# A change to a kernel

A Trainium2 kernel in raw Bass. Each change is traced through the code before it is run; then its result is given, and at the end why.

## The inputs

The reference program's inputs, by name, type and shape:

~~~text
L0_attn_x: float32 [1, 1024, 256]
L0_attn_Wq: float32 [16, 256, 16]
L0_attn_bq: float32 [16, 16]
L0_attn_Wk: float32 [16, 256, 16]
L0_attn_bk: float32 [16, 16]
L0_attn_Wv: float32 [16, 256, 16]
L0_attn_bv: float32 [16, 16]
L0_attn_Wo: float32 [256, 256]
L0_attn_bo: float32 [256]
L0_ffn_router_w: float32 [32, 256]
L0_ffn_router_b: float32 [32]
L0_ffn_gate_w: float32 [32, 192, 256]
L0_ffn_up_w: float32 [32, 192, 256]
L0_ffn_down_w: float32 [32, 256, 192]
L0_ffn_shared_gate_w: float32 [192, 256]
L0_ffn_shared_up_w: float32 [192, 256]
L0_ffn_shared_down_w: float32 [256, 192]
L1_attn_wq: float32 [256, 256]
L1_attn_wk: float32 [256, 256]
L1_attn_wv: float32 [256, 256]
L1_attn_wo: float32 [256, 256]
L1_ffn_w_norm: float32 [256]
L1_ffn_w_router: float32 [256, 32]
L1_ffn_w_gate: float32 [32, 256, 176]
L1_ffn_w_up: float32 [32, 256, 176]
L1_ffn_w_down: float32 [32, 176, 256]
L1_ffn_sw_gate: float32 [256, 704]
L1_ffn_sw_up: float32 [256, 704]
L1_ffn_sw_down: float32 [704, 256]
L1_ffn_w_shared_gate: float32 [256, 1]
~~~

## The kernel

This version passes the check below. Parts that the changes do not touch are left out, as marked.

~~~python
import numpy as np
import concourse.bass as bass
from concourse import mybir
from contextlib import ExitStack
F32 = mybir.dt.float32
BF16 = mybir.dt.bfloat16
I32 = mybir.dt.int32
U32 = mybir.dt.uint32
ALU = mybir.AluOpType
ACT = mybir.ActivationFunctionType
AX = mybir.AxisListType
P = 128
T = 1024
NT = T // P
D = 256
KD = D // P
H = 16
DH = D // H
HG = 4
NG = H // HG
CH = 512
NC = T // CH
TPC = CH // P
E = 32
K = 4
SCALE = DH ** -0.5
LN_EPS = 1e-5
RMS_EPS = 1e-6
BIG = 1.0e30
SKIP = float(1 << 20)
CAP = 128
PARTS = 3
Q_PARTS = ((0, 3, 0), (3, 3, 1), (6, 1, 2))
K_PARTS = ((0, 3), (3, 3), (6, 1))
NPROD = 7
KQ = NPROD * DH
NSH = 2
KX = KQ + NSH
ONES_AT = KQ // 32 * 32
INTER = (192, 176)
SHARED = (192, 704)
HALF = P // 2
FULL = 1
SFULL = tuple(w // P for w in SHARED)
UPC = 2 * FULL + 1
EW = KD * UPC * P + D
TILES = (64, 32)
E0 = (0, TILES[0])
R0 = (0, TILES[0] // 4)
NR = (E, E + 1)
SLOT_TILES = ((0, 2), (2, NT))
RING = 4
SLOTS_AT = D
GATES_AT = D + K
TOKEN_AT = D + 2 * K
W = TOKEN_AT + 1
def exp_steps():
    return [(c, b) for c in range(NC) for b in range(TPC * (c + 1))]
STEPS = exp_steps()
NSTEP = len(STEPS)
def max_units():
    units = []
    for i in range(NT):
        if i >= TPC:
            units += [(0, i, hh, 1, 0, CH) for hh in range(HG)]
        w = (i % TPC + 1) * P
        n = {1: 4, 2: 2, 3: 1, 4: 1}[w // P]
        units += [(1, i, hh, n, (i // TPC) * CH, w) for hh in range(0, HG, n)]
    return units
MAX_UNITS = max_units()
NMAX = len(MAX_UNITS)
RB = 3
PB = 3
def schedule():
    out = [("max", 0, u) for u in range(NMAX)] + [("rows", 0, c) for c in range(NC)]
    last = NG * NSTEP
    for st in range(last + 2):
        g, s = divmod(st, NSTEP)
        more = [("max", g + 1, u) for u in range(NMAX)][4 * s:4 * s + 4] if g + 1 < NG else []
        if g + 1 < NG and s == NSTEP - 2:
            more += [("rows", g + 1, c) for c in range(NC)]
        if s == TPC + 3 and g < NG:
            more.append(("turn", NC * g))
        if s == 3 and 0 < g < NG:
            more.append(("turn", NC * g - 1))
        for p in range(2):
            if st < last:
                out.append(("score", st, p))
            out += more[:1]
            more = more[1:]
        if st >= 2:
            out.append(("weigh", st - 2))
        out += more
    return out + [("turn", NC * NG - 1)]
SCHEDULE = schedule()
UNITS = [x for x in SCHEDULE if x[0] in ("max", "rows", "turn")]
UNIT_NO = {x: n for n, x in enumerate(UNITS)}
EMPTIED = [sum(y[0] != "rows" for y in UNITS[:n + 1]) for n in range(len(UNITS))]
ROWS_DONE = [sum(y[0] == "rows" for y in UNITS[:n + 1]) for n in range(len(UNITS))]
DIAGONAL = [b >= TPC * c for c, b in STEPS]
def masked_steps(st):
    g, s = divmod(st, NSTEP)
    return g * sum(DIAGONAL) + sum(DIAGONAL[:s + 1])
NORMS = (("attention0a", TPC), ("attention0b", TPC), ("output0", NT), ("experts0", TPC), ("sum0", NT),
         ("attention1", TPC), ("output1", NT), ("experts1", NT), ("sum1", NT))
SCALED = {name: n + 1 for n, (name, _) in enumerate(NORMS)}
NORMED = {name: sum(t for _, t in NORMS[:n]) for n, (name, _) in enumerate(NORMS)}
DVE_PARTS = ((0, 0), (0, 1))
POOL_PARTS = ((1, 0), (1, 1))
TURNS = tuple(f"{x}{L}" for L in range(2) for x in ("a", "y", "f"))
def turned(tag):
    return KD * TURNS.index(tag)
class Chain:
    def __init__(self, eng, sem):
        self.eng, self.sem, self.n = eng, sem, 0
    def step(self, ins):
        self.n += 1
        ins.then_inc(self.sem, 1)
    def wait(self, back=0):
        self.eng.wait_ge(self.sem, self.n - back)
    def link(self, ins):
        self.step(ins)
        self.wait()
def build(nc, a, out):
    ctx = ExitStack()
    with ctx:
        sems = {}
        def S(name):
            if name not in sems:
                sems[name] = ctx.enter_context(nc.semaphore(name))
            return sems[name]
        def left(L, m, j, part):
            who, those = ("pool", POOL_PARTS) if (m, j) in POOL_PARTS else ("dve", DVE_PARTS)
            return S(f"left{part}_{who}"), len(those) * L + those.index((m, j)) + 1
        def take_part(eng, L, m, j, part):
            eng.wait_ge(S(f"parts_p{part}_{L}"), 2 * m + j + 1)
            q = qkf[:, j, m, :]
            eng.tensor_tensor(q if part == 1 else parts[:, j, m, 2, :], q, parts[:, j, m, part - 1, :], ALU.subtract)\
               .then_inc(left(L, m, j, part)[0], 1)
        def sb(name, shape, dt=F32):
            return ctx.enter_context(nc.sbuf_tensor(name, shape, dt))
        qk_parts = [nc.dram_tensor(f"qk_parts{L}", (2, PARTS, DH, H, T), BF16).ap() for L in range(2)]
        slot_rows = [nc.dram_tensor(f"slot_rows{L}", (TILES[L] * P, W), F32).ap() for L in range(2)]
        acc = [[nc.dram_tensor(f"acc{L}_{x}", (T + P, D), F32).ap() for x in range(2)] for L in range(2)]
        xres = sb("xres", [P, NT, D])
        xn = sb("xn", [P, NT, W])
        xT = sb("xT", [P, KD, T])
        hb = sb("hb", [P, NT, D])
        identf = sb("identf", [P, P])
        identb = sb("identb", [P, P], BF16)
        mask_q = sb("mask_q", [P, P], BF16)
        before = sb("before", [P, P], BF16)
        ones = sb("ones", [P, P], BF16)
        stats = sb("stats", [P, NT, 6])
        mv = sb("mv", [P, NT, 2])
        rstd = sb("rstd", [P, NT])
        shift = sb("shift", [P, NT])
        ones_row = sb("ones_row", [1, P])
        msq = sb("msq", [P, NT])
        rs_half = sb("rs_half", [P, NT])
        rs_sq = sb("rs_sq", [P, NT])
        w_qkv = sb("w_qkv", [P, 3, KD, D])
        w_o = sb("w_o", [P, KD, D])
        bias_qk = sb("bias_qk", [P, 2, KD])
        bias_v = sb("bias_v", [P, D])
        bias_o = sb("bias_o", [P, D])
        cos_t = sb("cos_t", [P, T])
        sin_t = sb("sin_t", [P, T])
        V = sb("V", [P, NT, H, 32])
        w_sgu = sb("w_sgu", [P, KD, 2 * SHARED[1]])
        w_sdn = sb("w_sdn", [P, SFULL[1] + 1, D])
        w_rt = sb("w_rt", [P, KD, E + 1])
        b_rt = sb("b_rt", [P, E])
        w_nm = sb("w_nm", [P, D])
        QA = sb("QA", [P, H, T], BF16)
        KA = sb("KA", [P, H, T], BF16)
        X = sb("X", [P, 10240])
        qkf = X[:, 0:4096].rearrange("p (a m t) -> p a m t", a=2, m=KD)
        parts = X[:, 4096:10240].bitcast(BF16).rearrange("p (a m r t) -> p a m r t", a=2, m=KD, r=PARTS)
        probs = X[:, 0:PB * 2048].rearrange("p (n h t) -> p n h t", n=PB, h=HG)
        pv_sb = X[:, PB * 2048:PB * 2048 + 1024].rearrange("p (n t) -> p n t", n=2)
        y = X[:, PB * 2048 + 1024:PB * 2048 + 3072].rearrange("p (t n) -> p t n", t=NT)
        swapped = V[:, :, :, :].rearrange("p a b c -> p (a b c)")[:, 0:2 * T].rearrange("p (a t) -> p a t", a=2)
        by_cos = V[:, :, :, :].rearrange("p a b c -> p (a b c)")[:, 2 * T:4 * T].rearrange("p (a t) -> p a t", a=2)
        rden = sb("rden", [P, 2, TPC, HG])
        mx = sb("mx", [P, 2, NT, HG])
        nb = sb("nb", [P, NT, NSH, HG], BF16)
        mT = sb("mT", [NSH * HG, T], BF16)
        acts = QA[:, :, :].rearrange("p h t -> p (h t)").bitcast(F32)
        KAf = KA[:, :, :].rearrange("p h t -> p (h t)").bitcast(F32)
        rows = X[:, 0:RING * W].rearrange("p (r n) -> p r n", r=RING)
        rowsT = X[:, 1088:1600].rearrange("p (r k n) -> p r k n", r=2, k=KD)
        eact = X[:, 1600:2112].rearrange("p (r n) -> p r n", r=2)
# ... lines 194 to 234 left out
        ps = ctx.enter_context(nc.psum_tensor("ps", [P, 8, CH], F32))
        block = ctx.enter_context(nc.Block())
        @block.sync
        def _(sp):
# ... lines 239 to 242 left out
            def attention_weights(L):
                sp.dma_start(w_qkv[:, :, :, :], a[f"qkv{L}"].rearrange("a (k p) n -> p a k n", p=P))\
                  .then_inc(S(f"w_qkv{L}"), 16)
            def output_weights(L):
                sp.dma_start(w_o[:, :, :], a[f"wo{L}"].rearrange("(k p) n -> p k n", p=P)).then_inc(S(f"w_o{L}"), 16)
            def row_of(dst, name, sem):
                n = dst.shape[1]
                sp.dma_start(dst[:, :], a[name].rearrange("(o n) -> o n", o=1).broadcast_to([P, n])).then_inc(sem, 16)
            def expert_constants(L):
                n, f = (2 * SFULL[L] + 1) * P, SFULL[L]
                sp.dma_start(w_rt[:, :, 0:NR[L]], a[f"router{L}"].rearrange("(k p) n -> p k n", p=P))\
                  .then_inc(S(f"w_router{L}"), 16)
                sp.dma_start(w_sgu[:, :, 0:n], a[f"sgu{L}"]).then_inc(S(f"w_shared{L}"), 16)
                sp.dma_start(w_sdn[:, 0:f, :], a[f"sdn{L}"][0:f * P, :].rearrange("(c p) n -> p c n", p=P))\
                  .then_inc(S(f"w_shared{L}"), 16)
                sp.dma_start(w_sdn[0:SHARED[L] - f * P, f, :], a[f"sdn{L}"][f * P:SHARED[L], :])\
                  .then_inc(S(f"w_shared{L}"), 16)
            def empty_slots(L, i):
                sp.dma_start(slot_rows[L][i * P:(i + 8) * P, :].rearrange("(t p) d -> p t d", p=P),
                             empty[:, :].rearrange("p (o d) -> p o d", o=1).broadcast_to([P, 8, W]))\
                  .then_inc(S(f"slots_empty{L}"), 16)
            def zero_sums(L):
                sp.dma_start(acc[L][0][T:T + P, :], empty[:, 0:D]).then_inc(S(f"acc_start{L}"), 16)
                sp.dma_start(acc[L][1].rearrange("(t p) d -> p t d", p=P),
                             empty[:, 0:D].rearrange("p (o d) -> p o d", o=1).broadcast_to([P, NT + 1, D]))\
                  .then_inc(S(f"acc_start{L}"), 16)
# ... lines 269 to 271 left out
            for L in range(2):
# ... lines 273 to 275 left out
                for m in range(KD):
# ... lines 277 to 287 left out
                    for g in range(2 * m, 2 * m + 2):
                        hs = slice(HG * g, HG * (g + 1))
                        for r, n, part in Q_PARTS:
                            src = qk_parts[L][0, part:part + 1, :, hs, :].rearrange("o d h t -> o d (h t)")
                            sp.dma_start(QA[DH * r:DH * (r + n), hs, :].rearrange("p h t -> p (h t)"),
                                         src.broadcast_to([n, DH, HG * T])).then_inc(S(f"qa_rows{L}_{g}"), 16)
                        for r, n in K_PARTS:
                            src = qk_parts[L][1, 0:n, :, hs, :].rearrange("r d h t -> (r d) (h t)")
                            sp.dma_start(KA[DH * r:DH * (r + n), hs, :].rearrange("p h t -> p (h t)"), src)\
                              .then_inc(S(f"qa_rows{L}_{g}"), 16)
                if L == 0:
                    row_of(bias_o, "bo", S("bias_o"))
                    row_of(b_rt, "router_b", S("bias_o"))
                    row_of(w_nm, "w_norm", S("bias_o"))
                    sp.dma_start(cos_t[:, :], a["cos"]).then_inc(S("rope"), 16)
                    sp.dma_start(sin_t[:, :], a["sin"]).then_inc(S("rope"), 16)
                    expert_constants(0)
                    sp.wait_ge(S("empty"), 1)
                output_weights(L)
                for g in range(NG):
                    sp.wait_ge(S(f"maxT{L}"), NC * (g + 1))
                    for j in range(NSH):
                        sp.dma_start(QA[KQ + j:KQ + j + 1, HG * g:HG * (g + 1), :], mT[HG * j:HG * (j + 1), :])\
                          .then_inc(S(f"max_rows{L}"), 16)
                    if L == 0:
                        for i in range(16 * g, 16 * g + 16, 8):
                            empty_slots(0, i)
                        empty_slots(1, 8 * g)
                if L == 0:
                    zero_sums(0)
                    zero_sums(1)
                rest = INTER[L] - P
                def weights_in(r, e):
                    sp.dma_start(w_ex[:, r, :], a[f"ex{L}"][bass.ds(e, 1)].rearrange("o p n -> (o p) n"))\
                      .then_inc(S(f"w_ex_{r}"), 16)
                    sp.dma_start(w_rest[0:rest, r, :], a[f"dn{L}"][bass.ds(e, 1)].rearrange("o p n -> (o p) n"))\
                      .then_inc(S(f"w_rest_{r}"), 16)
                def experts_of(i):
                    if L == 1:
                        return [i + r for r in range(RING)]
                    return [sp.value_load(texp_i[0:1, bass.ds(i + r, 1)], min_val=0, max_val=E - 1)
                            for r in range(RING)]
# ... lines 330 to 342 left out
                for n in range(NC):
                    for x, dst in enumerate((shout, sum_odd)):
                        sp.dma_start(dst[:, n * TPC:(n + 1) * TPC, :],
                                     acc[L][x][n * CH:(n + 1) * CH, :].rearrange("(t p) d -> p t d", p=P))\
                          .then_inc(S(f"sums_in{L}_{n}"), 16)
                if L == 0:
# ... lines 349 to 355 left out
        def _(pool):
# ... lines 357 to 389 left out
            for L in range(2):
# ... lines 391 to 414 left out
                for st in range(NG * NSTEP):
# ... lines 416 to 421 left out
                    pool.affine_select(out=block_p, in_=block_p, compare_op=ALU.is_ge, fill=0.0, base=0,
                                       pattern=[[0, HG], [1, P]], channel_multiplier=-1).then_inc(S(f"masked{L}"), 1)
                pool.wait_ge(S(f"slots_empty{L}"), 16 * TILES[L] // 8)
                for i in range(NT):
# ... lines 426 to 434 left out
                def add_rows(blk, r):
                    i = blk * RING + r
                    pool.wait_ge(S("e_sb"), E0[L] + i + 1)
                    pool.tensor_tensor(pause[:, r:r + 1], empty[:, 0:1], empty[:, 1:2], ALU.add).then_inc(S("e_seen"), 1)
                    pool.wait_ge(S(f"acc_start{L}"), 16 * 3)
                    pool.indirect_dma_start(
                        out=acc[L][r % 2], out_offset=bass.IndirectOffsetOnAxis(ap=token[:, r:r + 1], axis=0),
                        in_=erows[:, r % 2, :], in_offset=None,
                        compute_op=ALU.add).then_inc(S(f"added_{r % 2}"), 16)
                for r in range(RING):
                    add_rows(0, r)
# ... lines 446 to 449 left out
        def _(pe):
            pe.wait_ge(S("consts"), 1)
            def turn_out(tag, n):
                return S("xT_act" if n == 0 else "xT_dve"), turned(tag) + KD
            def transposes(tag, src, ready):
                for n in range(NC):
                    pe.wait_ge(*ready[n])
                    for k in range(KD):
                        for i in range(TPC):
                            mm = pe.transpose(ps[:, KD * n + k, i * P:(i + 1) * P],
                                              src[:, TPC * n + i, k * P:(k + 1) * P], identf[:, :])
                        mm.then_inc(S("turned"), 1)
            for L in range(2):
# ... lines 463 to 467 left out
                for m in range(KD):
                    for j in range(2):
                        for n in range(NC):
# ... lines 471 to 474 left out
                            for k in range(KD):
                                mm = pe.matmul(ps[:, 4 + u % 4, :], w_qkv[:, j, k, m * P:(m + 1) * P],
                                               xT[:, k, n * CH:(n + 1) * CH], start=(k == 0), stop=(k == KD - 1))
                            mm.then_inc(S(f"qk_ps{L}"), 1)
                            u += 1
                if L == 0:
                    pe.wait_ge(S("bias_qkv"), 32)
                for i in range(NT):
                    pe.wait_ge(S(f"qk_sb{L}"), 5 + i // 2)
                    dst = ps[:, 4 + i // 2, i % 2 * D:(i % 2 + 1) * D]
                    for k in range(KD):
                        mm = pe.matmul(dst, xT[:, k, i * P:(i + 1) * P], w_qkv[:, 2, k, :],
                                       start=(k == 0), stop=(k == KD - 1 and L == 1))
                    if L == 0:
                        mm = pe.matmul(dst, ones_row[:, :], bias_v[0:1, :], start=False, stop=True)
                    mm.then_inc(S(f"v_ps{L}"), 1)
                def unit(x):
                    n = UNIT_NO[x]
                    bank = n % RB
                    if n >= RB:
                        if UNITS[n - RB][0] == "rows":
                            pe.wait_ge(S(f"maxT{L}"), ROWS_DONE[n - RB])
                        else:
                            pe.wait_ge(S(f"unit_out{L}"), EMPTIED[n - RB])
                    if x[0] == "max":
                        _, g, u = x
                        _, i, h0, nh, s0, w = MAX_UNITS[u]
                        for j in range(nh):
                            h = HG * g + h0 + j
                            diag = s0 + w == (i + 1) * P
                            mm = pe.matmul(ps[:, bank, j * w:(j + 1) * w], QA[0:KQ, h, i * P:(i + 1) * P],
                                           KA[0:KQ, h, s0:s0 + w], start=True, stop=not diag)
                            if diag:
                                mm = pe.matmul(ps[:, bank, (j + 1) * w - P:(j + 1) * w], identb[:, :], mask_q[:, :],
                                               start=False, stop=True)
                    elif x[0] == "rows":
                        _, g, c = x
                        pe.wait_ge(S(f"neg_max{L}"), g + 1)
                        for i in range(TPC):
                            mm = pe.matmul(ps[0:NSH * HG, bank, i * P:(i + 1) * P],
                                           nb[:, TPC * c + i, :, :].rearrange("p a h -> p (a h)"), identb[:, :],
                                           start=True, stop=True)
                    else:
                        pe.wait_ge(S(f"pv_sb{L}"), x[1] + 1)
                        for i in range(TPC):
                            mm = pe.transpose(ps[:, bank, i * P:(i + 1) * P], pv_sb[:, x[1] % 2, i * P:(i + 1) * P],
                                              identf[:, :])
                    mm.then_inc(S(f"unit{L}"), 1)
                def scores(st, p):
                    g, s = divmod(st, NSTEP)
                    c, b = STEPS[s]
                    off = max(0, b * P - c * CH)
                    if s == 0 and p == 0:
                        pe.wait_ge(S(f"max_rows{L}"), 16 * NSH * (g + 1))
                    if st >= 1:
                        pe.wait_ge(S(f"exp{L}"), 2 * st + p - 1)
                    for x in range(2):
                        h = HG * g + 2 * p + x
                        mm = pe.matmul(ps[:, 4 + 2 * p + x, off:CH], KA[0:KX, h, b * P:(b + 1) * P],
                                       QA[0:KX, h, c * CH + off:(c + 1) * CH], start=True, stop=True)
                    mm.then_inc(S(f"sc{L}"), 1)
                def weigh(st):
                    g, s = divmod(st, NSTEP)
                    c, b = STEPS[s]
                    off = max(0, b * P - c * CH)
                    n = NC * g + c
                    pe.wait_ge(S(f"exp{L}"), 2 * st + 2)
                    if DIAGONAL[s]:
                        pe.wait_ge(S(f"masked{L}"), masked_steps(st))
                    if b == 0 and n >= 1:
                        pe.wait_ge(S(f"pv_sb{L}"), n)
                    for x in range(HG):
                        mm = pe.matmul(ps[32 * x:32 * x + 32, RB, off:CH], V[:, b, HG * g + x, :],
                                       probs[:, st % PB, x, off:CH], start=(b == 0), stop=(b == TPC * (c + 1) - 1))
                    mm.then_inc(S(f"pv{L}"), 1)
                for x in SCHEDULE:
                    if x[0] == "max" and x[2] == 0:
                        pe.wait_ge(S(f"qa_rows{L}_{x[1]}"), 16 * (len(Q_PARTS) + len(K_PARTS)))
                    if x == ("score", 0, 0):
                        pe.wait_ge(S(f"v_sb{L}"), NT)
                        pe.wait_ge(S(f"v_pad{L}"), 1)
                        pe.wait_ge(S(f"k_ones{L}"), 1)
                    if x[0] == "score":
                        scores(*x[1:])
                    elif x[0] == "weigh":
                        weigh(x[1])
                    else:
# ... lines 562 to 564 left out
                pe.wait_ge(S(f"w_o{L}"), 16)
                pe.wait_ge(S(f"exp{L}"), 2 * NSTEP * NG)
                if L == 0:
                    pe.wait_ge(S("bias_o"), 48)
# ... lines 569 to 593 left out
                def shared_up(u):
                    n, j = divmod(u, nsc)
                    if u >= 2:
                        pe.wait_ge(S(f"s_act{L}"), u - 1)
                    for x in range(2 if j < SFULL[L] else 1):
                        col = (x * SFULL[L] + j if j < SFULL[L] else 2 * SFULL[L]) * P
                        for k in range(KD):
                            mm = pe.matmul(ps[:, 2 * (u % 2) + x, :], w_sgu[:, k, col:col + P],
                                           xT[:, k, n * CH:(n + 1) * CH], start=(k == 0), stop=(k == KD - 1))
                    mm.then_inc(S(f"s_gu{L}"), 1)
# ... lines 604 to 633 left out
                def e_transpose(blk, r, first):
                    i = blk * RING + r
                    pe.wait_ge(S(f"rows_{r}"), 16 * (R0[L] + blk + 1))
                    if not (first and r < 2):
                        pe.wait_ge(S("rowsT"), E0[L] + i - 1)
                    for k in range(KD):
                        mm = pe.transpose(ps[:, r % 2, k * P:(k + 1) * P], rows[:, r, k * P:(k + 1) * P], identf[:, :])
                    mm.then_inc(S("e_tr"), 1)
                def e_up(blk, r, first):
                    i = blk * RING + r
                    pe.wait_ge(S("rowsT"), E0[L] + i + 1)
                    pe.wait_ge(S(f"w_ex_{r}"), 16 * (R0[L] + blk + 1))
                    if not (first and r < 2):
                        pe.wait_ge(S("e_act"), 2 * (E0[L] + i - 1))
                    for m in range(UPC):
                        for k in range(KD):
                            col = (k * UPC + m) * P
                            mm = pe.matmul(ps[:, 2 + r % 2, m * P:(m + 1) * P], w_ex[:, r, col:col + P],
                                           rowsT[:, r % 2, k, :], start=(k == 0), stop=(k == KD - 1))
                    mm.then_inc(S("e_up"), 1)
                def e_down(blk, r, first):
                    i = blk * RING + r
                    pe.wait_ge(S("e_act"), 2 * (E0[L] + i) + 2)
                    pe.wait_ge(S(f"w_rest_{r}"), 16 * (R0[L] + blk + 1))
                    if not (first and r < 2):
                        pe.wait_ge(S("e_sb"), E0[L] + i - 1)
                    pe.matmul(ps[:, 4 + r % 2, 0:D], eact[:, r % 2, 0:P], w_ex[:, r, KD * UPC * P:EW],
                              start=True, stop=False)
                    mm = pe.matmul(ps[:, 4 + r % 2, 0:D], eact[0:erest, r % 2, P:2 * P], w_rest[0:erest, r, :],
                                   start=False, stop=True)
                    mm.then_inc(S("e_down"), 1)
                def e_block(blk, first, last):
                    for r in range(RING):
                        if not (last and r == RING - 1):
                            e_transpose(blk + (r + 1) // RING, (r + 1) % RING, first and r + 1 < RING)
                        e_up(blk, r, first)
                        if not (first and r == 0):
                            e_down(blk + (-1 if r == 0 else 0), (r - 1) % RING, first)
# ... lines 672 to 681 left out
        def _(act):
            for L in range(2):
                def xT_copy(tag):
                    for k in range(KD):
                        act.wait_ge(S("turned"), NC * turned(tag) + k + 1)
                        nc.scalar.activation(xT[:, k, 0:CH], ps[:, k, :], ACT.Copy).then_inc(S("xT_act"), 1)
                def norm(i, dst, src):
                    nc.scalar.activation(dst, src, ACT.Identity, bias=shift[:, i:i + 1], scale=rstd[:, i:i + 1])\
                      .then_inc(S("normed"), 1)
# ... lines 691 to 699 left out
                for m in range(KD):
                    for j in range(2):
                        for n in range(NC):
# ... lines 703 to 708 left out
                            else:
                                nc.scalar.activation(dst, ps[:, 4 + u % 4, :], ACT.Copy).then_inc(S(f"qk_sb{L}"), 1)
                    for part in range(2):
                        for j in range(2):
                            n = 2 * m + j
                            if part == 0 and L == 0:
                                act.wait_ge(S(f"qk_sb{L}"), (n + 1) * NC)
                            if part == 0 and L == 1:
                                act.wait_ge(S("roped"), n + 1)
                            if part == 1:
# ... lines 719 to 729 left out
                def exps(st, p):
                    c, b = STEPS[st % NSTEP]
                    off = max(0, b * P - c * CH)
                    act.wait_ge(S(f"sc{L}"), 2 * st + p + 1)
                    if p == 0 and st >= PB:
                        act.wait_ge(S(f"pv{L}"), st - PB + 1)
                    nc.scalar.activation(probs[:, st % PB, 2 * p:2 * p + 2, off:CH], ps[:, 4 + 2 * p:6 + 2 * p, off:CH],
                                         ACT.Exp, scale=SCALE).then_inc(S(f"exp{L}"), 1)
                def pv_copy(n):
                    g, c = divmod(n, NC)
                    act.wait_ge(S(f"pv{L}"), NSTEP * g + (TPC if c == 0 else NSTEP))
                    if n >= 2:
                        act.wait_ge(S(f"unit{L}"), UNIT_NO[("turn", n - 2)] + 1)
                    nc.scalar.activation(pv_sb[:, n % 2, :], ps[:, RB, :], ACT.Copy).then_inc(S(f"pv_sb{L}"), 1)
                for x in SCHEDULE:
                    if x[0] == "score":
                        exps(*x[1:])
                    elif x[0] == "rows":
                        _, g, c = x
                        act.wait_ge(S(f"unit{L}"), UNIT_NO[x] + 1)
                        if g >= 1:
                            act.wait_ge(S(f"max_rows{L}"), 16 * NSH * g)
                        nc.scalar.activation(mT[:, c * CH:(c + 1) * CH], ps[0:NSH * HG, UNIT_NO[x] % RB, :],
                                             ACT.Copy).then_inc(S(f"maxT{L}"), 1)
                    elif x[0] == "weigh":
                        g, s = divmod(x[1], NSTEP)
                        if s in (TPC - 1, NSTEP - 1):
                            pv_copy(NC * g + (s == NSTEP - 1))
                xT_copy(f"y{L}")
                act.wait_ge(S("scaled"), SCALED[f"output{L}"])
                for i in range(NT):
                    norm(i, hb[:, i, :], ps[:, 4 + i // 2, i % 2 * D:(i % 2 + 1) * D])
                act.wait_ge(S("scaled"), SCALED[f"experts{L}"])
                for i in range(TPC if L == 0 else NT):
                    norm(i, xn[:, i, 0:D] if L == 0 else hb[:, i, :], xres[:, i, :])
                xT_copy(f"f{L}")
                srest, erest = SHARED[L] - SFULL[L] * P, INTER[L] - P
                nsc = SFULL[L] + 1
                act.wait_ge(S(f"less_top{L}"), 1 + L)
                nc.scalar.activation(gate[:, :, :], gate[:, :, :], ACT.Exp).then_inc(S(f"gate_exp{L}"), 1)
# ... lines 770 to 786 left out
                def e_tile(blk, r, first):
                    i = blk * RING + r
                    act.wait_ge(S("e_tr"), E0[L] + i + 1)
                    if not (first and r < 2):
                        act.wait_ge(S("e_up"), E0[L] + i - 1)
                    nc.scalar.activation(rowsT[:, r % 2, :, :].rearrange("p k n -> p (k n)"),
                                         ps[:, r % 2, 0:D], ACT.Copy).then_inc(S("rowsT"), 1)
                def e_silu(blk, r, first):
                    i = blk * RING + r
                    act.wait_ge(S("e_up"), E0[L] + i + 1)
                    if not (first and r < 2):
                        act.wait_ge(S("e_act"), 2 * (E0[L] + i - 1))
                    nc.scalar.activation(esilu[:, r % 2, 0:P], ps[:, 2 + r % 2, 0:P], ACT.Silu).then_inc(S("e_silu"), 1)
                    nc.scalar.activation(esilu[HALF:HALF + erest, r % 2, P:2 * P], ps[0:erest, 2 + r % 2, 2 * P:3 * P],
                                         ACT.Silu).then_inc(S("e_silu"), 1)
                def rows_in(blk, r):
                    act.dma_start(rows[:, r, :], slot_rows[L][bass.ds((blk * RING + r) * P, P), :])\
                       .then_inc(S(f"rows_{r}"), 16)
                def e_block(blk, first, last):
                    for r in range(RING):
                        if not (last and r == RING - 1):
                            e_tile(blk + (r + 1) // RING, (r + 1) % RING, first and r + 1 < RING)
                        e_silu(blk, r, first)
                        if not last:
                            act.wait_ge(S("e_tr"), E0[L] + blk * RING + r + 1)
                            act.wait_ge(S("e_pick"), 2 * (E0[L] + blk * RING + r) + 2)
                            rows_in(blk + 1, r)
# ... lines 814 to 816 left out
                for r in range(RING):
                    rows_in(0, r)
                e_tile(0, 0, True)
                e_block(0, True, False)
                with act.Fori(1, TILES[L] // RING - 1) as blk:
                    e_block(blk, False, False)
                e_block(TILES[L] // RING - 1, False, True)
                act.wait_ge(S("scaled"), SCALED[f"sum{L}"])
                for i in range(NT):
                    norm(i, shout[:, i, :], shout[:, i, :])
        @block.vector
        def _(dve):
            ch = Chain(dve, S("dve_own"))
            v = nc.vector
            def inv_sqrt(dst, src, eps, t0, t1):
                y, half, sq = dst[:, t0:t1], rs_half[:, t0:t1], rs_sq[:, t0:t1]
                ch.link(v.tensor_scalar(half, src, eps, None, ALU.add))
                ch.link(v.tensor_scalar(y.bitcast(I32), half.bitcast(I32), -0.5, float(0x5F3759DF), ALU.mult, ALU.add))
                ch.link(v.tensor_scalar(half, half, -0.5, None, ALU.mult))
                for _ in range(3):
                    ch.link(v.tensor_tensor(sq, y, y, ALU.mult))
                    ch.link(v.tensor_tensor(sq, sq, half, ALU.mult))
                    ch.link(v.scalar_tensor_tensor(y, sq, 1.5, y, ALU.add, ALU.mult))
            def scales(t0, t1):
                ch.wait()
                for i in range(t0, t1):
                    ch.step(v.bn_aggr(mv[:, i, :], stats[:, i, :]))
                ch.wait()
                inv_sqrt(rstd, mv[:, t0:t1, 1], LN_EPS, t0, t1)
                v.scalar_tensor_tensor(shift[:, t0:t1], mv[:, t0:t1, 0], -1.0, rstd[:, t0:t1], ALU.mult, ALU.mult)\
                 .then_inc(S("scaled"), 1)
            def add_normed(stage, src, last=False):
                for i in range(NT):
                    dve.wait_ge(S("normed"), NORMED[stage] + i + 1)
                    ins = v.tensor_tensor(xres[:, i, :], xres[:, i, :], src[:, i, :], ALU.add)
                    if last:
                        ins.then_inc(S("final"), 1)
                        continue
                    ch.step(ins)
                    if i >= 1:
                        ch.wait(back=1 if i == 1 else 2)
                        ch.step(v.bn_stats(stats[:, i - 1, :], xres[:, i - 1, :]))
                if not last:
                    ch.wait(back=1)
                    ch.step(v.bn_stats(stats[:, NT - 1, :], xres[:, NT - 1, :]))
                    scales(0, NT)
            def norm_second_half():
                for i in range(TPC, NT):
                    v.tensor_scalar(xn[:, i, 0:D], xres[:, i, :], mv[:, i, 0:1], rstd[:, i:i + 1],
                                    ALU.subtract, ALU.mult).then_inc(S("normed_dve"), 1)
            def xT_copy(tag):
                for k in range(KD):
                    dve.wait_ge(S("turned"), NC * turned(tag) + KD + k + 1)
                    v.tensor_copy(xT[:, k, CH:T], ps[:, KD + k, :]).then_inc(S("xT_dve"), 1)
            halves = (list(range(0, TPC)), list(range(TPC, NT)))
            for L in range(2):
                for n in range(NC if L == 0 else 0):
                    dve.wait_ge(S(f"x_in{n}"), 16)
                    for i in halves[n]:
                        ch.step(v.bn_stats(stats[:, i, :], xres[:, i, :]))
                    scales(TPC * n, TPC * (n + 1))
                if L == 1:
                    norm_second_half()
                xT_copy(f"a{L}")
                for m in range(KD):
                    for j in range(2 if L == 1 else 0):
# ... lines 883 to 888 left out
                        ch.link(v.stream_shuffle(swapped[:, j, :], q, swap))
                        ch.link(v.tensor_tensor(swapped[:, j, :], swapped[:, j, :], sin_t[:, :], ALU.mult))
                        dve.wait_ge(S("by_cos"), n + 1)
                        v.tensor_tensor(q, by_cos[:, j, :], swapped[:, j, :], ALU.add).then_inc(S("roped"), 1)
                    for part in (1, 2):
                        for j in range(2):
                            if (m, j) in DVE_PARTS:
                                take_part(dve, L, m, j, part)
                for x in UNITS:
                    n = UNIT_NO[x]
                    if x[0] == "rows":
                        continue
                    dve.wait_ge(S(f"unit{L}"), n + 1)
                    if x[0] == "max":
                        _, g, u = x
                        part, i, h0, nh, _, w = MAX_UNITS[u]
                        v.tensor_reduce(mx[:, part, i, h0:h0 + nh],
                                        ps[:, n % RB, 0:nh * w].rearrange("p (h w) -> p h w", h=nh), AX.X, ALU.max)\
                         .then_inc(S(f"unit_out{L}"), 1)
                        if u == NMAX - 1:
                            dve.wait_ge(S(f"unit_out{L}"), EMPTIED[n])
                            ch.link(v.tensor_tensor(mx[:, 1, TPC:NT, :], mx[:, 1, TPC:NT, :], mx[:, 0, TPC:NT, :],
                                                    ALU.max))
                            ch.link(v.tensor_scalar(nb[:, :, 0, :], mx[:, 1, :, :], -1.0, None, ALU.mult))
                            v.scalar_tensor_tensor(nb[:, :, 1, :], mx[:, 1, :, :], -1.0, nb[:, :, 0, :],
                                                   ALU.mult, ALU.subtract).then_inc(S(f"neg_max{L}"), 1)
                    else:
                        g, c = divmod(x[1], NC)
                        t = ps[:, n % RB, :].rearrange("p (i h d) -> p i h d", i=TPC, h=HG)
                        ch.link(v.reciprocal(rden[:, c, :, :], t[:, :, :, DH]))
                        v.tensor_tensor(
                            y[:, TPC * c:TPC * (c + 1), HG * DH * g:HG * DH * (g + 1)].rearrange(
                                "p i (h d) -> p i h d", h=HG),
                            t[:, :, :, 0:DH],
                            rden[:, c, :, :].rearrange("p i (h o) -> p i h o", o=1).broadcast_to([P, TPC, HG, DH]),
                            ALU.mult).then_inc(S(f"unit_out{L}"), 1)
                xT_copy(f"y{L}")
                for i in range(NT):
                    dve.wait_ge(S(f"attn_proj{L}"), i // 2 * 2 + 2)
                    ch.step(v.bn_stats(stats[:, i, :], ps[:, 4 + i // 2, i % 2 * D:(i % 2 + 1) * D]))
                scales(0, NT)
                add_normed(f"output{L}", hb)
                if L == 0:
                    norm_second_half()
                if L == 1:
                    dve.wait_ge(S("scaled"), SCALED["experts1"])
                    ch.link(v.tensor_tensor(msq[:, :], rstd[:, :], rstd[:, :], ALU.mult))
                    ch.link(v.tensor_tensor(msq[:, :], msq[:, :], mv[:, :, 1], ALU.mult))
                    inv_sqrt(msq, msq[:, :], RMS_EPS, 0, NT)
                    for i in range(NT):
                        dve.wait_ge(S("normed"), NORMED["experts1"] + i + 1)
                        v.scalar_tensor_tensor(xn[:, i, 0:D], hb[:, i, :], msq[:, i:i + 1], w_nm[:, :],
                                               ALU.mult, ALU.mult).then_inc(S("xn_f1"), 1)
                xT_copy(f"f{L}")
                if L == 0:
                    dve.wait_ge(S("bias_o"), 48)
                for n, tiles in enumerate(halves):
                    t0, t1 = tiles[0], tiles[-1] + 1
                    dve.wait_ge(S(f"logits_ps{L}"), n + 1)
                    lps = ps[:, 4 + n, 0:TPC * NR[L]].rearrange("p (t e) -> p t e", t=TPC)
# ... lines 949 to 969 left out
                    with nc.allow_low_precision(reason="zeros and ones"):
                        v.tensor_reduce(picked[:, t0:t1, :], onehot[:, t0:t1].rearrange("p t k e -> p t e k"), AX.X,
                                        ALU.add).then_inc(S(f"picked{L}"), 1)
                srest, erest = SHARED[L] - SFULL[L] * P, INTER[L] - P
                nsc = SFULL[L] + 1
                actv = acts[:, 0:nsc * T].rearrange("p (c t) -> p c t", c=nsc)
                def shared_mult(u):
                    n, j = divmod(u, nsc)
                    dve.wait_ge(S(f"s_silu{L}"), u + 1)
                    if j < SFULL[L]:
                        ins = v.tensor_tensor(actv[:, j, n * CH:(n + 1) * CH], ps[:, 2 * (u % 2) + 1, :],
                                              ssilu[:, u % 2, :], ALU.mult)
                    else:
                        up = slice(HALF, HALF + srest)
                        ins = v.tensor_tensor(actv[0:srest, j, n * CH:(n + 1) * CH], ps[up, 2 * (u % 2), :],
                                              ssilu[up, u % 2, :], ALU.mult)
                    ins.then_inc(S(f"s_act{L}"), 1)
                if L == 0:
# ... lines 988 to 991 left out
                    v.tensor_scalar(upto_n[:, :], upto[:, :, :].rearrange("p a e -> p (a e)"), ntile[:, 0:1], None,
                                    ALU.mult).then_inc(S("upto_n"), 1)
                else:
                    v.tensor_tensor(gall[:, :, :], lg[:, :, 0:E], top[:, :, 0:1].broadcast_to([P, NT, E]),
# ... lines 996 to 1025 left out
                for t0, t1 in SLOT_TILES:
# ... lines 1027 to 1031 left out
                    v.tensor_copy(slot_i[:, t0 * K:t1 * K], slot[:, t0:t1, :].rearrange("p t k -> p (t k)"))\
                     .then_inc(S(f"slot_no{L}"), 1)
                    v.tensor_copy(xn[:, t0:t1, SLOTS_AT:GATES_AT], slot[:, t0:t1, :]).then_inc(S(f"slot_no{L}"), 1)
                ch.step(v.tensor_copy(own[:, :], own_first[:, :]))
                if L == 0:
# ... lines 1037 to 1040 left out
                    ch.link(v.tensor_reduce(texp, m3, AX.X, ALU.add))
                    v.tensor_scalar(texp_i[:, :], texp, float(E - 1), None, ALU.min).then_inc(S("tile_expert"), 1)
                for u in range(2 if L == 1 else 0, nsc * NC):
                    shared_mult(u)
                if L == 1:
                    for i in range(NT):
                        dve.wait_ge(S("sh_down1"), i + 1)
                        v.scalar_tensor_tensor(shout[:, i, :], ps[:, 6 + i % 2, 0:D], sgate[:, i:i + 1], hb[:, i, :],
                                               ALU.mult, ALU.add).then_inc(S("sh_sb1"), 1)
                def e_pick(blk, r, first):
                    i = blk * RING + r
                    dve.wait_ge(S(f"rows_{r}"), 16 * (R0[L] + blk + 1))
                    if not (first and L == 0):
                        dve.wait_ge(S(f"added_{r % 2}"), 16 * (E0[L] // 2 + 2 * blk + r // 2 - 1))
                        dve.wait_ge(S("e_seen"), E0[L] + i - RING + 1)
                    v.scalar_tensor_tensor(mine[:, r, :], rows[:, r, SLOTS_AT:GATES_AT], own[:, r:r + 1],
                                           rows[:, r, GATES_AT:TOKEN_AT], ALU.is_equal, ALU.mult).then_inc(S("e_pick"), 1)
                    v.tensor_copy(token[:, r:r + 1], rows[:, r, TOKEN_AT:W].bitcast(I32)).then_inc(S("e_pick"), 1)
                def e_gate(blk, r):
                    i = blk * RING + r
                    dve.wait_ge(S("e_pick"), 2 * (E0[L] + i) + 2)
                    v.tensor_reduce(egate[:, r:r + 1], mine[:, r, :], AX.X, ALU.add).then_inc(S("e_gate"), 1)
                def e_mult(blk, r, first):
                    i = blk * RING + r
                    dve.wait_ge(S("e_silu"), 2 * (E0[L] + i) + 2)
                    if not (first and r < 2):
                        dve.wait_ge(S("e_down"), E0[L] + i - 1)
                    v.tensor_tensor(eact[:, r % 2, 0:P], ps[:, 2 + r % 2, P:2 * P], esilu[:, r % 2, 0:P], ALU.mult)\
                     .then_inc(S("e_act"), 1)
                    up = slice(HALF, HALF + erest)
                    v.tensor_tensor(eact[0:erest, r % 2, P:2 * P], ps[up, 2 + r % 2, 2 * P:3 * P],
                                    esilu[up, r % 2, P:2 * P], ALU.mult).then_inc(S("e_act"), 1)
                def e_out(blk, r, first):
                    i = blk * RING + r
                    dve.wait_ge(S("e_down"), E0[L] + i + 1)
                    dve.wait_ge(S("e_gate"), E0[L] + i + 1)
                    if not (first and r < 2 and L == 0):
                        dve.wait_ge(S(f"added_{r % 2}"), 16 * (E0[L] // 2 + 2 * blk + r // 2))
                    v.tensor_scalar(erows[:, r % 2, :], ps[:, 4 + r % 2, 0:D], egate[:, r:r + 1], None, ALU.mult)\
                     .then_inc(S("e_sb"), 1)
                def e_block(blk, first, last):
                    for r in range(RING):
                        e_pick(blk, r, first)
                        e_mult(blk, r, first)
                        e_gate(blk, r)
                        if not (first and r == 0):
                            e_out(blk + (-1 if r == 0 else 0), (r - 1) % RING, first)
                    if not last:
                        v.tensor_scalar(own[:, :], own[:, :], float(RING * P), None, ALU.add).then_inc(S("own"), 1)
                        dve.wait_ge(S("own"), L * (TILES[0] // RING - 1) + blk + 1)
                last = TILES[L] // RING - 1
# ... lines 1092 to 1106 left out
def kernel(**inputs):
# ... lines 1108 to 1123 left out
    def up(gate, upw):
        n = gate.shape[-1] // P * P
        fill = [(0, 0)] * (gate.ndim - 1) + [(0, HALF - (gate.shape[-1] - n))]
        both = np.concatenate([gate[..., :n], upw[..., :n], np.pad(gate[..., n:], fill), np.pad(upw[..., n:], fill)],
                              axis=-1)
        return np.swapaxes(both.reshape(both.shape[:-2] + (KD, P, both.shape[-1])), -3, -2)
    def expert(gate, upw, down):
        return np.concatenate([up(gate, upw).reshape(E, P, -1), down[:, :P]], axis=-1)
# ... lines 1132 to 1144 left out
    d["cos"] = np.tile(np.cos(ang).T, (P // DH, 1)).astype(np.float32)
    d["sin"] = np.tile((np.sin(ang) * sign).T, (P // DH, 1)).astype(np.float32)
    nc = bacc.Bacc("TRN2", target_bir_lowering=False, num_devices=1)
    arrays, args = {}, {}
    for name, x in d.items():
        x = np.ascontiguousarray(x)
        arrays[f"in_{name}"] = x
        args[name] = nc.dram_tensor(f"in_{name}", x.shape, mybir.dt.from_np(x.dtype), kind="ExternalInput").ap()
    out = nc.dram_tensor("out_x", (T, D), F32, kind="ExternalOutput").ap()
# ... lines 1154 to 1157 left out
~~~

## The check

Each version is built for the chip and then run in the instruction-level simulator with its race detector on. The run must end, and the outputs must be finite and agree with the reference within bounds. A version can fail by a data race, a semaphore race, a deadlock, NaN or inf, wrong values, a read of memory that it has not written, or a refusal by the build. The simulator fills memory that was never written with NaN and refuses most reads of bytes that still belong to an earlier tile.

## Change 1, to the kernel above

~~~diff
--- before.py
+++ after.py
@@ -69,16 +69,30 @@
     return units
 MAX_UNITS = max_units()
 NMAX = len(MAX_UNITS)
+CHUNK_UNITS = [sum(u[1] < TPC * (c + 1) for u in MAX_UNITS) for c in range(NC)]
 RB = 3
 PB = 3
 def schedule():
-    out = [("max", 0, u) for u in range(NMAX)] + [("rows", 0, c) for c in range(NC)]
+    out = [("max", 0, u) for u in range(CHUNK_UNITS[0])] + [("rows", 0, 0)]
+    rest = [("max", 0, u) for u in range(CHUNK_UNITS[0], NMAX)] + [("rows", 0, 1)]
     last = NG * NSTEP
     for st in range(last + 2):
         g, s = divmod(st, NSTEP)
-        more = [("max", g + 1, u) for u in range(NMAX)][4 * s:4 * s + 4] if g + 1 < NG else []
-        if g + 1 < NG and s == NSTEP - 2:
-            more += [("rows", g + 1, c) for c in range(NC)]
+        if s == 0 and g + 1 < NG:
+            nxt = [("max", g + 1, u) for u in range(NMAX)]
+        more = []
+        if g == 0 and s < TPC:
+            more = rest[:7]
+            rest = rest[7:]
+            if s == TPC - 1:
+                more += rest
+        elif g + 1 < NG:
+            more = nxt[:6 if g == 0 else 4]
+            nxt = nxt[len(more):]
+        if g + 1 < NG:
+            for c in range(NC):
+                if s == ((6, NSTEP - 2)[c] if g else NSTEP - 2):
+                    more.append(("rows", g + 1, c))
         if s == TPC + 3 and g < NG:
             more.append(("turn", NC * g))
         if s == 3 and 0 < g < NG:
@@ -159,6 +173,7 @@
         msq = sb("msq", [P, NT])
         rs_half = sb("rs_half", [P, NT])
         rs_sq = sb("rs_sq", [P, NT])
+        rs_big = sb("rs_big", [P, NT])
         w_qkv = sb("w_qkv", [P, 3, KD, D])
         w_o = sb("w_o", [P, KD, D])
         bias_qk = sb("bias_qk", [P, 2, KD])
@@ -305,10 +320,11 @@
                     sp.wait_ge(S("empty"), 1)
                 output_weights(L)
                 for g in range(NG):
-                    sp.wait_ge(S(f"maxT{L}"), NC * (g + 1))
-                    for j in range(NSH):
-                        sp.dma_start(QA[KQ + j:KQ + j + 1, HG * g:HG * (g + 1), :], mT[HG * j:HG * (j + 1), :])\
-                          .then_inc(S(f"max_rows{L}"), 16)
+                    for c in range(NC):
+                        sp.wait_ge(S(f"maxT{L}"), NC * g + c + 1)
+                        for j in range(NSH):
+                            sp.dma_start(QA[KQ + j:KQ + j + 1, HG * g:HG * (g + 1), c * CH:(c + 1) * CH],
+                                         mT[HG * j:HG * (j + 1), c * CH:(c + 1) * CH]).then_inc(S(f"max_rows{L}"), 16)
                     if L == 0:
                         for i in range(16 * g, 16 * g + 16, 8):
                             empty_slots(0, i)
@@ -509,7 +525,7 @@
                                                start=False, stop=True)
                     elif x[0] == "rows":
                         _, g, c = x
-                        pe.wait_ge(S(f"neg_max{L}"), g + 1)
+                        pe.wait_ge(S(f"neg_max{L}"), NC * g + c + 1)
                         for i in range(TPC):
                             mm = pe.matmul(ps[0:NSH * HG, bank, i * P:(i + 1) * P],
                                            nb[:, TPC * c + i, :, :].rearrange("p a h -> p (a h)"), identb[:, :],
@@ -524,8 +540,8 @@
                     g, s = divmod(st, NSTEP)
                     c, b = STEPS[s]
                     off = max(0, b * P - c * CH)
-                    if s == 0 and p == 0:
-                        pe.wait_ge(S(f"max_rows{L}"), 16 * NSH * (g + 1))
+                    if b == 0 and p == 0:
+                        pe.wait_ge(S(f"max_rows{L}"), 16 * NSH * (NC * g + c + 1))
                     if st >= 1:
                         pe.wait_ge(S(f"exp{L}"), 2 * st + p - 1)
                     for x in range(2):
@@ -748,7 +764,7 @@
                         _, g, c = x
                         act.wait_ge(S(f"unit{L}"), UNIT_NO[x] + 1)
                         if g >= 1:
-                            act.wait_ge(S(f"max_rows{L}"), 16 * NSH * g)
+                            act.wait_ge(S(f"max_rows{L}"), 16 * NSH * (NC * (g - 1) + c + 1))
                         nc.scalar.activation(mT[:, c * CH:(c + 1) * CH], ps[0:NSH * HG, UNIT_NO[x] % RB, :],
                                              ACT.Copy).then_inc(S(f"maxT{L}"), 1)
                     elif x[0] == "weigh":
@@ -829,14 +845,18 @@
             ch = Chain(dve, S("dve_own"))
             v = nc.vector
             def inv_sqrt(dst, src, eps, t0, t1):
-                y, half, sq = dst[:, t0:t1], rs_half[:, t0:t1], rs_sq[:, t0:t1]
-                ch.link(v.tensor_scalar(half, src, eps, None, ALU.add))
-                ch.link(v.tensor_scalar(y.bitcast(I32), half.bitcast(I32), -0.5, float(0x5F3759DF), ALU.mult, ALU.add))
-                ch.link(v.tensor_scalar(half, half, -0.5, None, ALU.mult))
-                for _ in range(3):
-                    ch.link(v.tensor_tensor(sq, y, y, ALU.mult))
-                    ch.link(v.tensor_tensor(sq, sq, half, ALU.mult))
-                    ch.link(v.scalar_tensor_tensor(y, sq, 1.5, y, ALU.add, ALU.mult))
+                y, half, sq, big = (t[:, t0:t1] for t in (dst, rs_half, rs_sq, rs_big))
+                ch.step(v.tensor_scalar(sq, src, eps, None, ALU.add))
+                ch.link(v.tensor_scalar(half, src, eps, -0.5, ALU.add, ALU.mult))
+                ch.link(v.tensor_scalar(y.bitcast(I32), sq.bitcast(I32), -0.5, float(0x5F3759DF), ALU.mult, ALU.add))
+                ch.step(v.tensor_tensor(sq, y, y, ALU.mult))
+                ch.link(v.tensor_scalar(big, y, 1.5, None, ALU.mult))
+                ch.link(v.tensor_tensor(sq, sq, half, ALU.mult))
+                ch.link(v.scalar_tensor_tensor(sq, sq, 5.0 / 3.0, sq, ALU.add, ALU.mult))
+                ch.link(v.scalar_tensor_tensor(y, sq, 1.25, big, ALU.add, ALU.mult))
+                ch.link(v.tensor_tensor(sq, y, y, ALU.mult))
+                ch.link(v.tensor_tensor(sq, sq, half, ALU.mult))
+                ch.link(v.scalar_tensor_tensor(y, sq, 1.5, y, ALU.add, ALU.mult))
             def scales(t0, t1):
                 ch.wait()
                 for i in range(t0, t1):
@@ -905,12 +925,14 @@
                         v.tensor_reduce(mx[:, part, i, h0:h0 + nh],
                                         ps[:, n % RB, 0:nh * w].rearrange("p (h w) -> p h w", h=nh), AX.X, ALU.max)\
                          .then_inc(S(f"unit_out{L}"), 1)
-                        if u == NMAX - 1:
+                        if u + 1 in CHUNK_UNITS:
+                            c = CHUNK_UNITS.index(u + 1)
+                            its = slice(TPC * c, TPC * (c + 1))
                             dve.wait_ge(S(f"unit_out{L}"), EMPTIED[n])
-                            ch.link(v.tensor_tensor(mx[:, 1, TPC:NT, :], mx[:, 1, TPC:NT, :], mx[:, 0, TPC:NT, :],
-                                                    ALU.max))
-                            ch.link(v.tensor_scalar(nb[:, :, 0, :], mx[:, 1, :, :], -1.0, None, ALU.mult))
-                            v.scalar_tensor_tensor(nb[:, :, 1, :], mx[:, 1, :, :], -1.0, nb[:, :, 0, :],
+                            if c == 1:
+                                ch.link(v.tensor_tensor(mx[:, 1, its, :], mx[:, 1, its, :], mx[:, 0, its, :], ALU.max))
+                            ch.link(v.tensor_scalar(nb[:, its, 0, :], mx[:, 1, its, :], -1.0, None, ALU.mult))
+                            v.scalar_tensor_tensor(nb[:, its, 1, :], mx[:, 1, its, :], -1.0, nb[:, its, 0, :],
                                                    ALU.mult, ALU.subtract).then_inc(S(f"neg_max{L}"), 1)
                     else:
                         g, c = divmod(x[1], NC)
~~~

### Trace

1. The hunks, in order.
   - `CHUNK_UNITS` is new. `schedule()` starts group 0's scores after chunk 0 and places `rows` per chunk.
   - `rs_big` is a new [128, 8] fp32 SBUF tile.
   - SP: the `max_rows` DMAs are split per chunk `c` (rows KQ and KQ+1 of `QA`, columns of `mT`).
   - PE: the `neg_max` count becomes `NC*g+c+1`. The `max_rows` wait moves to every `b == 0` step, with count `16*NSH*(NC*g+c+1)`.
   - ACT: the `max_rows` wait before writing `mT` becomes per chunk.
   - DVE: `inv_sqrt` is rewritten, and `nb`/`mx` work is split into tile halves `its`.

2. `MAX_UNITS` by hand. Tiles 0..3 give 1, 2, 4, 4, which is 11 units. Tiles 4..7 give 5, 6, 8, 8, which is 27. So NMAX = 38 and `CHUNK_UNITS` = [11, 38]. NSTEP is 4 + 8 = 12. `rs_big` costs 32 bytes per partition.

3. The schedule for group 0. Eleven max units and `rows(0,0)` come first. `rest` holds 27 + 1 = 28 entries, and seven in each of steps 0..3 use it up, with `rows(0,1)` last in step 3. Step 4 is (c=1, b=0), so its rows unit is issued before it. From s=4 the next group's units go out six per step: 36 by s=9 and the last two at s=10, followed by `rows(1,0)` and `rows(1,1)` back to back. For g=1 and g=2, four per step gives 28 units by s=6, where `rows(g+1,0)` is placed (11 are needed). All 38 are out by s=9, and `rows(g+1,1)` comes at s=10. Every unit appears once and before its consumer.

4. Does the split of `nb` and `mx` leave a hazard on DVE? At u=10 the wait `unit_out >= EMPTIED[n]` covers all reduces so far, then `nb[:, 0:4]` is written. The last instruction reads `mx[:, 1, 0:4]` with no own wait. The next reduce, u=11, writes tile 4, which is disjoint. Tile 0 is next written for group g+1, after DVE waits on a PE unit issued behind `rows(g,0)`, and that unit waited `neg_max`. `nb` chunk 0 is overwritten only after `max(g+1,10)` finishes on PE, behind both rows units of group g; the Trainium skill says matmuls complete in program order. `neg_max` rises 1, 2, 3, 4 in the order PE expects.

5. `inv_sqrt`. With s = -0.5·x·y², the code forms 1.5·y·(s² + 5s/3 + 1.25) = y·(1.875 + 2.5s + 1.5s²), the third-order step, then one Newton step. An initial residual near 0.07 falls to about 1e-4 and then to about 1e-8. For `msq`, src and dst are the same bytes, but both readers of `src` finish before `y` is written, through the `ch.link` on the second. `big` and `sq` are both complete at the link on `big`. Values and order hold.

6. Bank reuse: `unit` waits on `EMPTIED[n-3]` or `ROWS_DONE[n-3]`, both recomputed from the new `UNITS`. Scores use banks 4..7, weigh uses bank 3 and units use 0..2. No bank is shared.

7. Does the earlier start of `probs` overwrite `parts` in X? Exps wait for `sc`, and the first score waits for `max_rows`. SP issues those DMAs after its whole m loop, as before. Lines 277 to 287 are left out, but the chain has the same origin as it had, now through chunk 0. The diff does not loosen it.

8. `max_rows` in group 0. SP waits `maxT >= 1` and issues two DMAs, 0 to 32. PE's `score(0,0)` waits 32. `rows(0,1)` is behind that score on PE, ACT's copy is behind the unit, and SP's next two DMAs are behind `maxT >= 2`. So the increments 33..64 start only after 32 was reached. That wait is sound. Step 4 waits 64.

9. `max_rows` in group 1. `rows(1,0)` and `rows(1,1)` are adjacent on PE at st=10. ACT copies (1,0) after waiting 32 and copies (1,1) after waiting `16 * NSH * (NC * (g - 1) + c + 1)` = 64. Step 4's score reached 64 long before, so both are already met. SP then runs `wait_ge(maxT, 3)`, two DMAs, `wait_ge(maxT, 4)`, two DMAs. The question is what keeps the second pair from being in flight with the first. PE's `rows(1,1)` waits on `unit_out` and `neg_max`, ACT's waits 64, and SP's waits `maxT`. None needs `max_rows` at 96.

10. The consumer at st=12 (g=1, c=0, b=0) waits `16 * NSH * (NC * 1 + 0 + 1)` = 96. Four DMAs can then be raising the semaphore from 64 toward 128. The value 96 can come from the j=0 DMA of chunk 0 plus j=0 of chunk 1, while j=1 of chunk 0 has not landed. The DMA page of the Trainium skill states that completion is not FIFO per issuing engine, and warns that two DMAs in flight on one semaphore can satisfy an intermediate count early. The score would read `QA[113, heads 4..7, 0:512]` unordered with its write. The old code waited for the full group total, and ACT's old wait kept the next group's DMAs behind it, so no such intermediate count existed.

11. Groups 2 and 3. `rows(2,0)` is at s=6 and `rows(2,1)` at s=10 of group 1. PE's only `max_rows` waits are at s=0 and s=4, and ACT's for (2,1) is 32·4 = 128. The pair raising 128 to 160 is again unordered with the pair raising 160 to 192, and st=24 waits 160. The time between them makes a real inversion unlikely but is no ordering. Group 3 and layer 1 have the same form.

12. Is the ACT side of `mT` safe? Chunk c of group 2 waits 96 for c=0. PE's st=12 passed its own 96 on the same ambiguous count, but st=16 waited 128, the full total. `rows(2,0)` sits at s=6, that is st=18, behind st=16, so the `mT` reads are complete. Only the c=0 score waits with g >= 1 are loose.

13. Deadlock: each `rows` unit needs only DVE reduces issued earlier, and each score needs only rows issued earlier. `pv_copy` and turns keep their distance. The new DMA slices hold 4 × 512 elements on both sides, inside `QA` and `mT`. No cycle or illegal operand appears.

14. Weighing: arithmetic, unit order, banks and DVE hazards close. What remains is the wait for 96 on `max_rows`, reachable by increments of two unordered DMA pairs on every schedule of the program. A race detector should meet it as a semaphore wait that different increments can satisfy; the dependent `QA` access is the same fault seen as data. The forecast is a semaphore race at the first score of group 1.

Verdict before the run: it fails with a semaphore race (chance of passing: 14 in 100).

### Result

The version failed with a semaphore race.

~~~text
SemaphoreRace: PE (I-1542) waits for semaphore $121 max_rows0 >= 96, which can be met by SP (I-129) (incremented it to 80), SP (I-130) (incremented it to 96) and also by SP (I-132) (incremented it to 112), SP (I-133) (incremented it to 128): on hardware the wait may pass after either.
~~~

## Trying a fix

Step 10 found this fault. I-1542 is the first score of group 1, waiting for 96 on `max_rows0`; SP's I-129 and I-130 are chunk 0's pair, I-132 and I-133 chunk 1's. Each pair must start only after the earlier pair has landed; one SP wait supplies that everywhere.

~~~diff
--- before.py
+++ after.py
@@ -323,4 +323,6 @@
                     for c in range(NC):
                         sp.wait_ge(S(f"maxT{L}"), NC * g + c + 1)
+                        if NC * g + c >= 1:
+                            sp.wait_ge(S(f"max_rows{L}"), 16 * NSH * (NC * g + c))
                         for j in range(NSH):
                             sp.dma_start(QA[KQ + j:KQ + j + 1, HG * g:HG * (g + 1), c * CH:(c + 1) * CH],
~~~

Every increment beyond a pair's total is now ordered after all increments that the total counts, so the waits of PE and ACT are sound in all groups and both layers. SP waits only for DMAs it has already issued, so no cycle arises, and no semaphore is added. The remaining risk is a left-out wait on `max_rows` that still uses the old counts, or a second race so far hidden; both look less likely than a pass. Chance of passing: 87 in 100.

The patched version passed the check.

The pass confirms that ordering the pairs on `max_rows{L}` removes the race. The left-out lines ran with the rest in that check but cannot be read here, and the patched version was not run on a chip. The patch cures the fault and gives up the overlap of the chunk pairs. "Each pair must start only after the earlier pair has landed" is too strong: one semaphore per chunk, with the waits of PE and ACT recounted, would also serve.

## Why change 1 failed

A wait for at least a count is sound when each increment it did not count is ordered after the wait, or after the increments it counted. That comes from the semaphore's form: it adds up increments and does not tell whose they are. Before the change, PE asked for `16 * NSH * (g + 1)`, a whole group, and ACT's `16 * NSH * g` held back the next group's copies. On a chip the score could read stale `QA` rows.

The trace in hindsight. The forecast was right. Step 10 decided it, and step 9 had shown why neither ACT nor SP separates the pairs.

Recounted and holding: 11 and 38 units, 28 entries in `rest`, ACT waits of 32 and 64, and 160 at st=24. Step 7 rests on left-out lines in SP's m loop. Step 11's same race in groups 2 and 3 and in layer 1 has no message of its own; the patched version orders the pairs there too, by the same SP wait. Its pass supports steps 4, 5 and 6 in the simulator.

To carry over. When a change splits one DMA group into chunks that keep counting on one semaphore, check at each intermediate count whether a later chunk's DMAs can already be in flight. If they can, and are not ordered after the earlier chunk's increments, the count does not show that the earlier chunk has landed.
